# A change to a kernel

A Trainium2 kernel in raw Bass. Each change is traced through the code before it is run; then its result is given, and at the end why.

## The inputs

From the reference program:

~~~python
kernel_name = 'mk_hybrid_d1_jaxref_r4_16d077'
~~~

The reference program's inputs, by name, type and shape:

~~~text
L0_attn_a_x: float32 [16, 512, 512]
L0_attn_a_Wq: float32 [512, 512]
L0_attn_a_Wk: float32 [512, 512]
L0_attn_a_Wv: float32 [512, 512]
L0_attn_a_Wbeta: float32 [16, 512]
L0_attn_a_Wg1: float32 [32, 512]
L0_attn_a_Wg2: float32 [512, 32]
L0_attn_a_g_norm: float32 [512]
L0_attn_a_Wo: float32 [512, 512]
L0_attn_b_Wq: float32 [512, 512]
L0_attn_b_Wk: float32 [128, 512]
L0_attn_b_Wv: float32 [128, 512]
L0_attn_b_memory: float32 [128, 128]
L0_attn_b_memory_norm: float32 [128, 1]
L0_attn_b_memory_weight: float32 [1]
L0_ffn_W: float32 [512, 512]
L0_ffn_b: float32 [512]
L0_ffn_lora_A: float32 [8, 16, 512]
L0_ffn_lora_B: float32 [8, 512, 16]
L0_ffn_gate_w: float32 [8, 512]
L0_ffn_gate_b: float32 [8]
~~~

## The kernel

This version passes the check below. Parts that the changes do not touch are left out, as marked.

~~~python
from contextlib import ExitStack
import concourse.bass as bass
from concourse import mybir
F32 = mybir.dt.float32
F32R = mybir.dt.float32r
ALU = mybir.AluOpType
ACT = mybir.ActivationFunctionType
AX = mybir.AxisListType
P = 128
KT = 4
D = P * KT
H = 16
HD = D // H
HPT = P // HD
SPAN = 256
TS = SPAN // P
C = 64
NB = 32
LN_EPS = 1e-5
EPS = 1e-6
def split3(pe, out, a_hi, a_lo, b_hi, b_lo, first, last):
    pe.matmul(out, a_hi, b_hi, start=first, stop=False)
    pe.matmul(out, a_hi, b_lo, start=False, stop=False)
    return pe.matmul(out, a_lo, b_hi, start=False, stop=last)
def delta_rule_layer(nc, dims, x_in, w_main, w_gb, w_g2, g_norm, ident_in, masks_in, ones_in, out):
    NBATCH, SEQ = dims
    SPB = SEQ // SPAN
    tri_dram = nc.dram_tensor("tri_dram", [TS * 4, H, NB, NB], F32, kind="Internal").ap()
    beta_dram = nc.dram_tensor("beta_dram", [TS * 4, H, NB], F32, kind="Internal").ap()
    inv_dram = nc.dram_tensor("inv_dram", [TS * 4, H, NB, NB], F32, kind="Internal").ap()
    with ExitStack() as ctx:
        def sb(name, shape, dt=F32):
            return ctx.enter_context(nc.sbuf_tensor(name, shape, dt))
        def sem(name):
            return ctx.enter_context(nc.semaphore(name))
        bank = [ctx.enter_context(nc.psum_tensor(f"span_bank{n}", [P, 512], F32)) for n in range(8)]
        BA, BB, BC, BD = bank[0], bank[1], bank[2], bank[3]
        NW = 4
        w_hi = sb("w_hi", [P, NW, KT, D], F32R)
# ... lines 40 to 46 stand in the diff
        head_ones = sb("head_ones", [P, P])
        eps_t = sb("eps_t", [P, 1])
        minus_half = sb("minus_half", [P, TS])
        ln_eps = sb("ln_eps", [P, TS])
        x_sp = sb("x_sp", [P, TS, D])
        x_res = sb("x_res", [P, TS, D])
# ... lines 53 to 56 left out
        x_hi = sb("x_hi", [P, KT, SPAN], F32R)
        x_lo = sb("x_lo", [P, KT, SPAN], F32R)
        sq = sb("sq", [P, KT, SPAN])
        r_norm = sb("r_norm", [P, KT, SPAN])
# ... lines 61 to 73 stand in the diff
        uw = sb("uw", [P, TS, H, 2 * HD])
        gt = sb("gt", [P, 2, TS, KT, HD])
        state = sb("state", [P, SPB * 4 + 1, KT * HD])
        o_hi = sb("o_hi", [P, KT, SPAN], F32R)
        o_lo = sb("o_lo", [P, KT, SPAN], F32R)
        og_both = sb("og_both", [P, 2, KT, SPAN])
        og, og_sq = og_both[:, 0, :, :], og_both[:, 1, :, :]
        rhs2 = og_both[:, :, :, :].rearrange("p c g i -> p (c g i)").rearrange("p (t h e) -> p t h e", t=TS, h=H)
        w_in = sem("w_in"); w_split = sem("w_split"); c_in = sem("c_in"); pool_consts = sem("pool_consts"); dve_consts = sem("dve_consts")
# ... lines 83 to 89 stand in the diff
        gate_proj = sem("gate_proj"); gate_ready = sem("gate_ready")
        ktok = sem("ktok"); rhs_k_ready = sem("rhs_k_ready")
        kk_ready = sem("kk_ready"); tri_ready = sem("tri_ready")
        tri_out = sem("tri_out"); lane_in = sem("lane_in"); inv_ready = sem("inv_ready")
        inv_out = sem("inv_out"); inv_in = sem("inv_in")
        u0_mm = sem("u0_mm"); u0_ready = sem("u0_ready"); p_mm = sem("p_mm"); rhs2_ready = sem("rhs2_ready")
        u1_mm = sem("u1_mm"); uw_ready = sem("uw_ready")
        mw_mm = sem("mw_mm"); qeff_ready = sem("qeff_ready"); gt_mm = sem("gt_mm"); gt_ready = sem("gt_ready")
        chain_mm = sem("chain_mm"); state_ready = sem("state_ready")
        o_mm = sem("o_mm"); og_ready = sem("og_ready"); sq2_ready = sem("sq2_ready"); ms_ready = sem("ms_ready")
        ro_ready = sem("ro_ready"); ogn_ready = sem("ogn_ready"); ohi_ready = sem("ohi_ready"); olo_ready = sem("olo_ready")
        wo_mm = sem("wo_mm"); x2_ready = sem("x2_ready"); x2_stored = sem("x2_stored")
        dve_own = sem("dve_own"); ln_ready = sem("ln_ready"); ln2_ready = sem("ln2_ready"); pool_own = sem("pool_own")
        x_rows = x_in.rearrange("b (s t p) d -> b s p t d", p=P, t=TS)
        out_rows = out.rearrange("b (s t p) d -> b s p t d", p=P, t=TS)
        def at(b, s, per, k):
            return b * (SPB * per) + (s * per + k)
# ... lines 107 to 120 left out
        def _(sp):
            sp.sem_inc(x2_ready, CREDIT)
            sp.sem_inc(x2_stored, STORE_CREDIT)
            for n in range(NW):
                if n:
                    sp.wait_ge(w_split, 2 * n)
# ... lines 127 to 133 stand in the diff
            sp.dma_start(gnorm_half[:, :], g_norm).then_inc(c_in, 16)
# ... lines 135 to 141 stand in the diff
                        i0 = NB * (pb % 2)
                        sp.dma_start(tri_dram[t * 4 + pb].rearrange("h j i -> j h i"),
                                     tri[NB * pb:NB * pb + NB, s, t, :, :, i0:i0 + NB].rearrange("j g e i -> j (g e) i")
                                     ).then_inc(tri_out, 16)
                sp.wait_ge(beta_out, at(b, s, 16, 16))
                sp.dma_start(lane_b[:, :], beta_dram.rearrange("u h i -> (u h) i")).then_inc(lane_in, 16)
                sp.wait_ge(tri_out, at(b, s, 16 * TS * 4, 16 * TS * 4))
                sp.dma_start(lane_t[:, :, :], tri_dram.rearrange("u h j i -> (u h) j i")).then_inc(lane_in, 16)
            def from_lanes(b, s):
                sp.wait_ge(inv_ready, at(b, s, 1, 1))
                sp.dma_start(inv_dram.rearrange("u h j i -> (u h) j i"), lane_t[:, :, :]).then_inc(inv_out, 16)
                sp.wait_ge(inv_out, at(b, s, 16, 16))
                for t in range(TS):
                    for pb in range(4):
                        sp.dma_start(inv_b[NB * pb:NB * pb + NB, t, :, :],
# ... lines 157 to 163 left out
            def begin(first, second, third):
                to_lanes(*first)
                from_lanes(*first)
                to_lanes(*second)
# ... lines 168 to 180 left out
        def _(pool):
# ... lines 182 to 186 left out
            pool.wait_ge(c_in, 80)
# ... lines 188 to 192 left out
            def output_lo(b, s):
                for t in range(TS):
                    cols = slice(P * t, P * t + P)
                    pool.wait_ge(ohi_ready, at(b, s, TS, t + 1))
                    pool.tensor_tensor(o_lo[:, :, cols], og[:, :, cols], o_hi[:, :, cols].bitcast(F32), ALU.subtract).then_inc(olo_ready, 1)
            def begin(first, second, third):
                inverse_std(*first)
                inverse_std(*second)
# ... lines 201 to 210 left out
        def _(act):
            for n in range(NW):
                act.wait_ge(w_in, 16 * (n + 1))
# ... lines 214 to 219 stand in the diff
                act.dma_start(x_sp[:, :, :], x_rows[b % NBATCH, s]).then_inc(x_loaded, 16)
            def turned(b, s):
                for n in range(2):
                    act.wait_ge(xT_ready, at(b, s, 2, n + 1))
                    act.activation(x_hi[:, 2 * n:2 * n + 2, :], (BA, BD)[n][:, :], ACT.Copy).then_inc(xhi_ready, 1)
            def take_k(b, s, n):
                g = slice(2 * n, 2 * n + 2)
                act.wait_ge(kproj, at(b, s, 2, n + 1))
                act.activation(kq[:, g, 0, :], (BC, BD)[n][:, :].rearrange("p (g i) -> p g i", g=2), ACT.Silu).then_inc(ksilu_ready, 1)
                act.wait_ge(ksilu_ready, at(b, s, 2, n + 1))
# ... lines 230 to 239 stand in the diff
                               ACT.Silu).then_inc(q_ready, 1)
            def take_gate(b, s):
                for n in range(2):
                    act.wait_ge(gate_proj, at(b, s, 2, n + 1))
                    act.activation(gate[:, s, 2 * n:2 * n + 2, :], (BA, BB)[n][:, :], ACT.Tanh, scale=0.5).then_inc(gate_ready, 1)
            def k_inverse_norms(b, s):
# ... lines 246 to 248 left out
                for n in range(2):
                    v = r_norm[:, 2 * n:2 * n + 2, :]
                    act.wait_ge(ln_ready, at(b, s, 2, n + 1))
                    act.activation(v, v, ACT.Exp, scale=-0.5).then_inc(rk_ready, 1)
            def take_v(b, s, t):
                act.wait_ge(vproj, at(b, s, TS, t + 1))
                act.activation(rhs[:, s, t, :, 0:HD], (BA, BB)[t][:, :].rearrange("p (h e) -> p h e", h=H),
                               ACT.Copy).then_inc(v_ready, 1)
            def take_k_rows(b, s):
                for t in range(TS):
                    act.wait_ge(ktok, at(b, s, TS, t + 1))
                    act.activation(rhs[:, s, t, :, HD:2 * HD], (BD, BC)[t][:, :].rearrange("p (h e) -> p h e", h=H),
                                   ACT.Copy).then_inc(rhs_k_ready, 1)
            def take_upper(b, s, q):
                t, n = divmod(q, 2)
                act.wait_ge(u0_mm, at(b, s, 2 * TS, q + 1))
                act.activation(uw[:, t, 8 * n:8 * n + 8, :], bank[4 + q][:, :].rearrange("p (h e) -> p h e", h=8),
                               ACT.Copy).then_inc(u0_ready, 1)
            def take_lower(b, s, q):
                t, n = divmod(q, 2)
                act.wait_ge(u1_mm, at(b, s, 2 * TS, q + 1))
                act.activation(uw[:, t, 8 * n:8 * n + 8, :], bank[4 + q][:, :].rearrange("p (h e) -> p h e", h=8),
                               ACT.Copy).then_inc(uw_ready, 1)
            def take_transition(b, s):
                act.wait_ge(gt_mm, at(b, s, 1, 1))
                for half in range(2):
                    act.activation(gt[:, half, :, :, :].rearrange("p t g e -> p (t g e)"), bank[6 + half][:, 0:SPAN],
                                   ACT.Copy, scale=-1.0).then_inc(gt_ready, 1)
# ... lines 277 to 279 left out
            def output_inverse_rms(b, s):
                for n in range(2):
                    act.wait_ge(ms_ready, at(b, s, 2, n + 1))
                    act.activation(og_sq[:, 2 * n:2 * n + 2, :], bank[4 + n][:, :], ACT.Ln, bias=eps_t[:, 0:1],
                                   scale=1.0 / (4 * HD)).then_inc(ln2_ready, 1)
                for n in range(2):
                    v = og_sq[:, 2 * n:2 * n + 2, :]
                    act.wait_ge(ln2_ready, at(b, s, 2, n + 1))
                    act.activation(v, v, ACT.Exp, scale=-0.5).then_inc(ro_ready, 1)
            def output_hi(b, s):
                act.wait_ge(ogn_ready, at(b, s, KT, KT))
                for t in range(TS):
                    act.activation(o_hi[:, :, P * t:P * t + P], og[:, :, P * t:P * t + P], ACT.Copy).then_inc(ohi_ready, 1)
# ... lines 293 to 350 left out
                    take_v(*further, 1)
                    act.preload_act_table_set(SILU_SET)
            def end(now):
                pass
# ... lines 355 to 361 stand in the diff
            def features(out_ap, w, g):
                for k in range(KT):
                    last = split3(pe, out_ap, w_hi[:, w, k, P * g:P * g + P], w_lo[:, w, k, P * g:P * g + P],
                                  x_hi[:, k, :], x_lo[:, k, :], k == 0, k == KT - 1)
                return last
            def turned(b, s, first=False):
                pe.wait_ge(xn_ready, at(b, s, TS, TS))
                if not first:
                    pe.wait_ge(v_ready, at(b, s, TS, -1))
                    pe.wait_ge(rhs_k_ready, at(b, s, TS, 0))
                for n in range(2):
                    for g in range(2):
                        for t in range(TS):
                            k = 2 * n + g
                            last = pe.transpose((BA, BD)[n][:, SPAN * g + P * t:SPAN * g + P * t + P],
                                                xn[:, t, P * k:P * k + P], ident[:, :])
                    last.then_inc(xT_ready, 1)
            def project_k(b, s, n):
                if n == 0:
                    for part in range(2):
                        pe.wait_ge(xhi_ready, at(b, s, 2, part + 1))
                        pe.wait_ge(xlo_ready, at(b, s, 2, part + 1))
                        for g in range(2):
                            for k in (2 * part, 2 * part + 1):
                                for i, (w, x) in enumerate(((w_hi, x_hi), (w_hi, x_lo), (w_lo, x_hi))):
                                    last = pe.matmul(BC[:, SPAN * g:SPAN * g + SPAN], w[:, 0, k, P * g:P * g + P], x[:, k, :],
                                                     start=part == g == k == i == 0, stop=part == 1 and k == KT - 1 and i == 2,
                                                     skip_group_check=True)
                else:
                    for g in range(2):
                        last = features(BD[:, SPAN * g:SPAN * g + SPAN], 0, 2 * n + g)
                last.then_inc(kproj, 1)
            def project_gb(b, s, first=False):
                if not first:
                    pe.wait_ge(v_ready, at(b, s, TS, 0))
                for k in range(KT):
                    last = split3(pe, BB[0:HD + H, 0:SPAN], gb_hi[:, k, :], gb_lo[:, k, :],
                                  x_hi[:, k, :], x_lo[:, k, :], k == 0, k == KT - 1)
                last.then_inc(gb_proj, 1)
            def project_q(b, s, n):
                if n:
                    pe.wait_ge(ksilu_ready, at(b, s, 2, 1))
                for g in range(2):
                    last = features((BA, BC)[n][:, SPAN * g:SPAN * g + SPAN], 1, 2 * n + g)
# ... lines 406 to 413 left out
                pe.wait_ge(sq_ready, at(b, s, 2, n + 1))
                pe.matmul((BD, BC)[n][:, :], head_ones[:, :], sq[:, 2 * n:2 * n + 2, :],
                          start=True, stop=True).then_inc(ss_ready, 1)
# ... lines 417 to 423 stand in the diff
                        pe.wait_ge(x2_ready, at(*behind, TS, CREDIT + TS))
# ... lines 425 to 431 stand in the diff
                for k in range(KT):
                    last = split3(pe, (BA, BB)[t][:, :], x_hi[:, k, P * t:P * t + P], x_lo[:, k, P * t:P * t + P],
                                  w_hi[:, 2, k, :], w_lo[:, 2, k, :], k == 0, k == KT - 1)
# ... lines 435 to 441 left out
            def triangles(b, s, t):
                for e in range(HPT):
                    if t:
                        pe.wait_ge(tri_ready, at(b, s, TS * HPT, e + 1))
                    rows = slice(HD * e, HD * e + HD)
                    for g in range(KT):
                        for half in range(2):
                            i0 = P * t + C * half
                            last = pe.matmul(bank[4 + e][C * half:C * half + C, 2 * C * g:2 * C * g + 2 * C],
                                             kq[rows, g, 0, i0:i0 + C], kq[rows, g, 0:s + 2:s + 1, i0:i0 + C],
# ... lines 452 to 506 left out
            def query_corrections(b, s):
                pe.wait_ge(uw_ready, at(b, s, 2 * TS, 2 * TS))
                for t in range(TS):
                    for h in range(H):
                        g, e = h // HPT, h % HPT
                        for half in range(2):
                            rows = slice(C * half, C * half + C)
# ... lines 514 to 516 left out
            def transitions(b, s):
                for t in range(TS):
                    for h in range(H):
                        g, e = h // HPT, h % HPT
                        c0 = (t * KT + g) * HD
                        for half in range(2):
                            rows = slice(C * half, C * half + C)
# ... lines 524 to 534 left out
            def without_state(b, s):
                pe.wait_ge(gt_ready, at(b, s, 2, 2))
                for t in range(TS):
                    for h in range(H):
                        g, e = h // HPT, h % HPT
                        for half in range(2):
                            rows = slice(C * half, C * half + C)
                            pe.matmul(outer(2 * t + half, h), uw[rows, t, h, 0:HD], tri[rows, s, t, g, e, C:2 * C],
                                      start=t == 0 and g == 0, stop=False, skip_group_check=True)
            def state_inputs(b, s):
                pe.wait_ge(qeff_ready, at(b, s, 2, 2))
                for t in range(TS):
                    for h in range(H):
                        g = h // HPT
                        for half in range(2):
                            rows = slice(C * half, C * half + C)
                            pe.matmul(onward(2 * t + half, h), rhs[rows, s, t, h, HD:2 * HD], uw[rows, t, h, 0:HD],
                                      start=t == 0 and g == 0, stop=False, skip_group_check=True)
            def chain(b, s, c):
# ... lines 554 to 556 left out
                for h in range(H):
                    g, e = h // HPT, h % HPT
                    r = slice(HD * e, HD * e + HD)
                    last = pe.matmul(onward(c, h), gt[r, half, t, g, :],
                                     state[r, 4 * s + c, HD * g:HD * g + HD], start=False, stop=g == KT - 1, skip_group_check=True)
                last.then_inc(chain_mm, 1)
                for h in range(H):
                    g, e = h // HPT, h % HPT
                    r = slice(HD * e, HD * e + HD)
                    last = pe.matmul(outer(c, h), state[r, 4 * s + c, HD * g:HD * g + HD],
# ... lines 567 to 574 left out
                              start=True, stop=True).then_inc(ms_ready, 1)
            def output(b, s, t, further, ahead):
                if further:
                    if t == 0:
                        pe.wait_ge(ksilu_ready, at(*further, 2, 2))
                    else:
                        pe.wait_ge(beta_ready, at(*further, 1, 1))
                elif t == 0:
                    pe.wait_ge(x2_ready, at(b, s, TS, CREDIT))
                    if ahead:
                        pe.wait_ge(rhs_k_ready, at(*ahead, TS, TS))
                        pe.wait_ge(v_ready, at(*ahead, TS, TS))
                pe.wait_ge(ohi_ready, at(b, s, TS, t + 1))
                pe.wait_ge(olo_ready, at(b, s, TS, t + 1))
                for k in range(KT):
                    last = split3(pe, (BD, BB)[t][:, :], o_hi[:, k, P * t:P * t + P], o_lo[:, k, P * t:P * t + P],
                                  w_hi[:, 3, k, :], w_lo[:, 3, k, :], k == 0, k == KT - 1)
                last.then_inc(wo_mm, 1)
            def begin(first, second, third):
                for span in (first, second):
                    turned(*span, first=span is first)
# ... lines 596 to 598 left out
                    project_gb(*span, first=span is first)
# ... lines 600 to 607 left out
                    if span is second:
# ... lines 609 to 661 left out
        def _(dve):
            for n in range(NW):
                dve.wait_ge(w_split, 2 * n + 1)
                dve.tensor_tensor(w_lo[:, n, :, :].rearrange("p k n -> p (k n)"), stage[:, :],
                                  w_hi[:, n, :, :].rearrange("p k n -> p (k n)").bitcast(F32), ALU.subtract).then_inc(w_split, 1)
# ... lines 667 to 672 stand in the diff
            dve.wait_ge(pool_consts, 4)
            own = [0]
            def mark(ins):
# ... lines 676 to 688 left out
            def normalise(b, s, first=False):
                if not first:
# ... lines 691 to 693 left out
                for t in range(TS):
                    dve.tensor_scalar(xn[:, t, :], x_sp[:, t, :], mv[:, t, 0:1], rstd[:, t:t + 1],
                                      ALU.subtract, ALU.mult).then_inc(xn_ready, 1)
            def split_x(b, s):
                for n in range(2):
# ... lines 699 to 704 stand in the diff
                    dve.wait_ge(rk_ready, at(b, s, 2, n + 1))
                    dve.tensor_tensor(kq[:, g, 0, :], kq[:, g, 0, :], r_norm[:, g, :], ALU.mult).then_inc(k_ready, 1)
            def invert(b, s, columns):
                if columns[0] == 1:
# ... lines 709 to 711 left out
                    mark(dve.scalar_tensor_tensor(lane_t[:, :, :], lane_t[:, :, :], -1.0,
                                                  lane_b[:, :].rearrange("p (o i) -> p o i", o=1).to_broadcast([P, NB, NB]),
                                                  ALU.mult, ALU.mult))
                for m in columns:
                    n = NB - 1 - m
                    prod = lane_p[:, 0:m * n].rearrange("p (j i) -> p j i", j=m)
                    dve.wait_ge(dve_own, own[0])
                    mark(dve.tensor_tensor(prod, lane_t[:, 0:m, m:m + 1].to_broadcast([P, m, n]),
                                           lane_t[:, m:m + 1, m + 1:NB].to_broadcast([P, m, n]), ALU.mult))
                    dve.wait_ge(dve_own, own[0])
                    mark(dve.tensor_tensor(lane_t[:, 0:m, m + 1:NB], lane_t[:, 0:m, m + 1:NB], prod, ALU.add))
                if columns[-1] == NB - 2:
                    dve.wait_ge(dve_own, own[0])
                    mark(dve.tensor_tensor(lane_t[:, :, :], lane_t[:, :, :],
                                           lane_b[:, :].rearrange("p (j o) -> p j o", o=1).to_broadcast([P, NB, NB]), ALU.mult))
                    dve.wait_ge(dve_own, own[0])
                    dve.tensor_copy(lane_t[:, :, :].rearrange("p j i -> p (j i)")[:, 0:NB * NB:NB + 1],
# ... lines 729 to 736 left out
            def correct_lower(b, s, q, behind):
# ... lines 738 to 742 left out
                dve.tensor_tensor(rhs2[:, t, hs, :], rhs[:, s, t, hs, :],
                                  bank[4 + q][:, :].rearrange("p (h e) -> p h e", h=8),
                                  ALU.subtract).then_inc(rhs2_ready, 1)
# ... lines 746 to 772 left out
            def add_residual(b, s, t):
                if t == 0:
                    dve.wait_ge(res_loaded, at(b, s, 16, 16))
                dve.wait_ge(wo_mm, at(b, s, TS, t + 1))
                dve.tensor_tensor(x_res[:, t, :], x_res[:, t, :], (BD, BB)[t][:, :], ALU.add).then_inc(x2_ready, 1)
            def begin(first, second, third):
# ... lines 779 to 789 stand in the diff
                normalise(*third)
                invert(*first, range(1, NB - 1))
                clear_marks()
            COLUMNS = dict(split=range(1, 2), product=range(2, 5), under=range(5, 12), queries=range(12, 15), transitions=range(15, 23),
                           inputs=range(23, 26), chain0=range(26, 27), chain1=range(27, 28), chain2=range(28, 29),
                           values=range(29, NB - 1))
            def step(behind, now, ahead, further, beyond):
# ... lines 797 to 805 left out
                correct_lower(*now, 2, behind)
                correct_lower(*now, 3, behind)
                if further:
                    statistics(*beyond)
                invert_ahead("under")
                correct_queries(*now)
                invert_ahead("queries")
# ... lines 813 to 818 stand in the diff
                advance(*now, 0)
                invert_ahead("chain0")
                advance(*now, 1)
                invert_ahead("chain1")
# ... lines 823 to 839 left out
DH = D // (NQ * NKV)
# ... lines 841 to 847 left out
NH = NQ * NKV
SCORE_LAG = 7
# ... lines 850 to 866 left out
def token_layers(nc, dims, x2_in, w_ffn, b_ffn, lora_b, gate_b, w_q, w_kv, mem_aug_in, mem_w_in, ident_in, rank_mask_in, sel_in, head_rows_in, out):
    NBATCH, SEQ = dims
    NT = SEQ // P
    with ExitStack() as ctx:
        def sb(name, shape, dt=F32):
            return ctx.enter_context(nc.sbuf_tensor(name, shape, dt))
        def sem(name):
            return ctx.enter_context(nc.semaphore(name))
# ... lines 875 to 938 left out
        w_in = sem("row_w_in"); w_hi_done = sem("row_w_hi"); w_lo_done = sem("row_w_lo"); c_in = sem("row_c_in")
        pool_consts = sem("row_pool_consts"); mem_consts = sem("mem_consts")
        x_loaded = [sem("row_x_loaded0"), sem("row_x_loaded1")]
        x_stored = sem("row_x_stored")
        of_norm = lambda name: [sem(f"{name}_{f}") for f in ("ffn0", "attn", "ffn1")]
        of_ffn = lambda name: [sem(f"{name}_{f}") for f in ("ffn0", "ffn1")]
        var_ready = of_norm("row_var"); var_eps_ready = sem("row_var_eps"); rstd_ready = of_norm("row_rstd"); xn_ready = of_norm("row_xn")
# ... lines 946 to 950 left out
        q_mm = sem("q_mm"); qhi_ready = sem("row_qhi"); qlo_ready = sem("row_qlo"); qrelu_ready = sem("qrelu_ready"); qexpm_ready = sem("qexpm_ready"); qelu_ready = sem("qelu_ready")
        k_mm = sem("row_k_mm"); khi_ready = sem("row_khi"); klo_ready = sem("row_klo"); v_mm = sem("row_v_mm"); vT_ready = sem("vT_ready")
        vtok_mm = sem("vtok_mm"); v_ready = sem("row_v_ready")
        ksel_mm = sem("ksel_mm"); keven_ready = sem("keven_ready"); kodd_ready = sem("kodd_ready"); qsel_mm = sem("qsel_mm"); qstack_ready = sem("qstack_ready")
        mem_mm = sem("mem_mm"); amem_ready = sem("amem_ready"); amem_added = sem("amem_added")
        max_mm = sem("max_mm"); max_ready = sem("max_ready"); maxT_mm = sem("maxT_mm"); shift_ready = sem("shift_ready"); shift_in = sem("shift_in")
        score_mm = sem("score_mm"); exp_ready = sem("exp_ready"); av_mm = sem("av_mm"); av_ready = sem("av_ready")
        avT_mm = sem("avT_mm"); avn_ready = sem("avn_ready"); adot_added = sem("adot_added"); dve_own = sem("row_dve_own")
        x2_rows = x2_in.rearrange("b (t p) d -> b p t d", p=P)
        out_rows = out.rearrange("b (t p) d -> b p t d", p=P)
        def at(b, per, k):
            return b * per + k
# ... lines 963 to 1008 left out
        def _(sp):
# ... lines 1010 to 1013 left out
            for dst, src in ((mem_aug, mem_aug_in), (mem_w, mem_w_in), (bias_bc, b_ffn), (gate_b_bc, gate_b),
                             (ident2, ident_in)):
                sp.dma_start(dst[:, :], src).then_inc(c_in, 16)
            sp.dma_start(head_rows[:, :, :].rearrange("p h c -> p (h c)"), head_rows_in).then_inc(c_in, 16)
            sp.dma_start(rank_mask[:, :, :].rearrange("p e j -> p (e j)"), rank_mask_in).then_inc(c_in, 16)
# ... lines 1019 to 1043 left out
        def _(pool):
# ... lines 1045 to 1048 left out
            pool.wait_ge(c_in, 112)
# ... lines 1050 to 1093 left out
        def _(act):
            for n, (dst, size) in enumerate(((wf_hi, KT * FW), (lb_hi, D), (wq_hi, KT * D), (wkv_hi, KT * 2 * DKV), (sel, (2 * HP + 2) * P))):
                act.wait_ge(w_in, 16 * (n + 1))
                d2 = dst[:, :] if n == 1 else dst[:, :, :].rearrange("p k n -> p (k n)")
                act.activation(d2, stage[:, 0:size], ACT.Copy).then_inc(w_hi_done, 1)
            act.wait_ge(c_in, 112)
            act.activation(mem_w[:, :], mem_w[:, :], ACT.Tanh, scale=0.5).then_inc(mem_consts, 1)
            def norm_hi(b, f, t):
                act.wait_ge(xT_ready[f], at(b, NT, t + 1))
                act.activation(x_hi[:, :, P * t:P * t + P], ps[:, TURN_BANK[f][t], :].rearrange("p (k i) -> p k i", k=KT),
                               ACT.Copy).then_inc(xhi_ready[f], 1)
            def take_xa(b, f, c, t):
                act.wait_ge((left_mm, right_mm)[c][f], at(b, NT, t + 1))
                act.activation(xa[f][:, t, ER // 2 * c:ER // 2 * (c + 1)],
                               ps[:, (LEFT_BANK[f], RIGHT_BANK[f])[c][t], D // 2:D // 2 + ER // 2], ACT.Copy).then_inc(xa_ready[f], 1)
# ... lines 1109 to 1111 left out
            def take_xat(b, f):
                act.wait_ge(xaT_mm[f], at(b, 1, 1))
                act.activation(xat_hi[:, :], ps[:, XAT_BANK[f], :], ACT.Copy).then_inc(xathi_ready[f], 1)
# ... lines 1115 to 1121 left out
            def attention(b, following):
                def take_q(n):
                    act.activation(q_hi[:, n, :], ps[:, 4 + n, :], ACT.Copy).then_inc(qhi_ready, 1)
# ... lines 1125 to 1130 left out
                def q_pair(m):
                    act.wait_ge(qsel_mm, at(b, NQ * HP, m + 1))
                    act.activation(q_stack[:, m, :], ps[:, (HP + m) % STACK_BANKS, :], ACT.Copy).then_inc(qstack_ready, 1)
# ... lines 1134 to 1145 left out
                for g in range(NH + OUT_LAG):
                    for j in range(2):
                        first = 1 + 2 * g + j
# ... lines 1149 to 1152 left out
                        for m, h, tt in scores_of(g, j):
# ... lines 1154 to 1162 left out
                            act.activation(probs[:, h % PROBS, tt, :], ps[:, m % STACK_BANKS, :], ACT.Exp,
                                           scale=float(DH) ** -0.5).then_inc(exp_ready, 1)
                        quad, i = divmod(g - MAXT_LAG, 4)
                        if j == 1 and i == 0 and 0 <= quad < QUADS:
# ... lines 1167 to 1169 left out
                            act.activation(shift[:, :], ps[0:4, bank_of("maxT", quad), :], ACT.Copy, scale=-1.0).then_inc(shift_ready, 1)
# ... lines 1171 to 1174 left out
                        if (i, j) == (NT - 1, 0) and 0 <= quad < QUADS:
# ... lines 1176 to 1178 left out
                            act.activation(av_sb[:, :], ps[:, 6, :], ACT.Copy).then_inc(av_ready, 1)
                if following:
                    take_xa(following, 0, 0, NT - 1)
            def between(b, following):
# ... lines 1183 to 1201 left out
                if following is not None:
                    act.wait_ge(v_mm, at(following, 1, 1))
                    act.activation(vT, ps[:, V_BANK, :], ACT.Copy).then_inc(vT_ready, 1)
# ... lines 1205 to 1208 left out
                if following is not None:
# ... lines 1210 to 1212 left out
                    act.activation(k_hi[:, :], ps[:, K_BANK, :], ACT.Copy).then_inc(khi_ready, 1)
            in_order(begin, attention, between)
        @block.tensor
        def _(pe):
            pe.wait_ge(w_lo_done, 4)
            pe.wait_ge(w_hi_done, 5)
            pe.wait_ge(c_in, 112)
# ... lines 1220 to 1372 left out
            def attention(b, following):
# ... lines 1374 to 1397 left out
                def maximum(g, st):
# ... lines 1399 to 1404 left out
                    rows = rows_of(kv, g >= SCORE_LAG)
                    pe.matmul(ps[:, bank, :], q_stack[rows, qt, P * st:P * st + P], k_stack[rows, kv, :],
                              start=True, stop=True).then_inc(max_mm, 1)
                def score(m, h, tt):
# ... lines 1409 to 1415 left out
                    rows = rows_of(kv, h != NH - SCORE_LAG)
# ... lines 1417 to 1432 left out
                for g in range(NH + OUT_LAG):
                    for j in range(2):
                        now = scores_of(g, j)
                        first = 1 + 2 * g + j
# ... lines 1437 to 1489 left out
        def _(dve):
            for n, (lo, hi, size) in enumerate(((wf_lo, wf_hi, KT * FW), (lb_lo, lb_hi, D), (wq_lo, wq_hi, KT * D),
# ... lines 1492 to 1494 left out
                dve.tensor_tensor(flat(lo), stage[:, 0:size], flat(hi).bitcast(F32), ALU.subtract).then_inc(w_lo_done, 1)
# ... lines 1496 to 1500 left out
            dve.wait_ge(c_in, 112)
# ... lines 1502 to 1513 left out
            def normalise(b, f, t):
                dve.wait_ge(var_ready[f], at(b, NT, t + 1))
                dve.wait_ge(rstd_ready[f], at(b, NT, t + 1))
                dve.tensor_scalar(xn[f][t], xs[:, b % 2, t, :], mv[:, f, t, 0:1], rstd[:, f, t:t + 1],
                                  ALU.subtract, ALU.mult).then_inc(xn_ready[f], 1)
# ... lines 1519 to 1533 left out
            def norm_lo(b, f, t):
                dve.wait_ge(xhi_ready[f], at(b, NT, t + 1))
                dve.tensor_tensor(x_lo[:, :, P * t:P * t + P], ps[:, TURN_BANK[f][t], :].rearrange("p (k i) -> p k i", k=KT),
                                  x_hi[:, :, P * t:P * t + P].bitcast(F32), ALU.subtract).then_inc(xlo_ready[f], 1)
            def take_left(b, f, t):
# ... lines 1539 to 1543 left out
                dve.tensor_tensor(x2, x2, ps[:, LEFT_BANK[f][t], 0:D // 2], ALU.add).then_inc(left_added[f], 1)
            def take_right(b, f, t):
# ... lines 1546 to 1548 left out
                dve.tensor_tensor(x2, x2, ps[:, RIGHT_BANK[f][t], 0:D // 2], ALU.add).then_inc(right_added[f], 1)
            def gates(b, f):
# ... lines 1551 to 1558 left out
                dve.tensor_tensor(lpf, lgf, lmaxf.rearrange("p (t o) -> p t o", o=1).to_broadcast([P, NT, NE]),
                                  ALU.subtract).then_inc(ldiff_ready[f], 1)
# ... lines 1561 to 1584 left out
            def take_xat(b, f):
                dve.wait_ge(xathi_ready[f], at(b, 1, 1))
                dve.tensor_tensor(xat_lo[:, :], ps[:, XAT_BANK[f], :], xat_hi[:, :].bitcast(F32), ALU.subtract).then_inc(xatlo_ready[f], 1)
# ... lines 1588 to 1607 left out
            def attention(b, following):
                def take_q_lo(n):
                    dve.wait_ge(qhi_ready, at(b, NQ, n + 1))
                    dve.tensor_tensor(q_lo[:, n, :], ps[:, 4 + n, :], q_hi[:, n, :].bitcast(F32), ALU.subtract).then_inc(qlo_ready, 1)
# ... lines 1612 to 1676 left out
            def between(b, following):
# ... lines 1678 to 1710 left out
                if following is not None:
# ... lines 1712 to 1714 left out
                    dve.tensor_tensor(k_lo[:, :], ps[:, K_BANK, :], k_hi[:, :].bitcast(F32), ALU.subtract).then_inc(klo_ready, 1)
            in_order(begin, attention, between)
def kernel(L0_attn_a_x, L0_attn_a_Wq, L0_attn_a_Wk, L0_attn_a_Wv, L0_attn_a_Wbeta, L0_attn_a_Wg1, L0_attn_a_Wg2, L0_attn_a_g_norm,
# ... lines 1718 to 1722 left out
    def by_input(w):
        w = np.asarray(w)
        o, d = w.shape
        return np.ascontiguousarray(w.T.reshape(d // P, P, o).transpose(1, 0, 2).reshape(P, -1))
    def on_all(v):
        v = np.asarray(v).reshape(1, -1)
        return np.ascontiguousarray(np.broadcast_to(v, (P, v.shape[1])))
    j = np.arange(C)
    causal = np.concatenate([j[:, None] < j[None, :], j[:, None] <= j[None, :]], 1).astype(np.float32)
    e = np.arange(NE)
    sel = np.zeros((4, 2, DH, 2, 4, DH), np.float32)
    for kind, parts in enumerate(((0, 2), (1,), (0, 1), (2,))):
        for part in parts:
            sel[kind, :, :, :, part] = np.eye(2 * DH, dtype=np.float32).reshape(2, DH, 2, DH)
    sel = sel.reshape(4, 2 * DH, P).transpose(1, 0, 2)
    q_sel = np.zeros((NKV // 2, 2 * DH, 2, NKV // 2, P), np.float32)
    for pair in range(NKV // 2):
        q_sel[pair, :, :, pair] = sel[:, 0:2]
    sel = np.concatenate([q_sel.reshape(P, NKV * P), np.tile(sel[:, 2:4].reshape(2 * DH, 2 * P), (NKV // 2, 1))], 1)
    row = np.arange(P)
    head_rows = np.stack([np.stack([row // 64 == e, row == 64 * e + 3 * DH], 1) for e in range(2)], 1).astype(np.float32).reshape(P, 4)
    x = np.ascontiguousarray(np.asarray(L0_attn_a_x))
    w_f, lora_a, gate_w = np.asarray(L0_ffn_W), np.asarray(L0_ffn_lora_A).reshape(ER, D), np.asarray(L0_ffn_gate_w)
    arrays = {
# ... lines 1747 to 1753 stand in the diff
        "in_head_ones": np.kron(np.eye(HPT), np.ones((HD, HD))).astype(np.float32),
        "in_w_ffn": by_input(np.concatenate([w_f[:D // 2], lora_a[:ER // 2], gate_w, w_f[D // 2:], lora_a[ER // 2:]], 0)),
        "in_b_ffn": on_all(L0_ffn_b),
        "in_lora_b": np.ascontiguousarray(np.asarray(L0_ffn_lora_B).transpose(0, 2, 1).reshape(ER, D)),
        "in_gate_b": on_all(L0_ffn_gate_b),
        "in_w_q": by_input(L0_attn_b_Wq),
        "in_w_kv": by_input(np.concatenate([np.asarray(L0_attn_b_Wk), np.asarray(L0_attn_b_Wv)], 0)),
        "in_mem_aug": np.concatenate([np.asarray(L0_attn_b_memory), np.asarray(L0_attn_b_memory_norm)], 1),
# ... lines 1762 to 1764 left out
        "in_rank_mask": on_all(e[None, :] < e[:, None]).astype(np.float32),
    }
    arrays = {k: np.ascontiguousarray(v) for k, v in arrays.items()}
# ... lines 1768 to 1772 left out
    delta_rule_layer(nc, dims, a["in_x"], a["in_w_main"], a["in_w_gb"], a["in_w_g2"], a["in_g_norm"], a["in_ident"],
# ... lines 1774 to 1778 left out
~~~

## The check

Each version is built for the chip and then run in the instruction-level simulator with its race detector on. The run must end, and the outputs must be finite and agree with the reference within bounds. A version can fail by a data race, a semaphore race, a deadlock, NaN or inf, wrong values, a read of memory that it has not written, or a refusal by the build. The simulator fills memory that was never written with NaN and refuses most reads of bytes that still belong to an earlier tile.

## Change 1, to the kernel above

~~~diff
--- before.py
+++ after.py
@@ -40,7 +40,7 @@
         w_lo = sb("w_lo", [P, NW, KT, D], F32R)
         gb_hi = sb("gb_hi", [P, KT, HD + H], F32R)
         gb_lo = sb("gb_lo", [P, KT, HD + H], F32R)
-        g2 = sb("g2", [HD, D])
+        g2 = sb("g2", [3 * HD, D], F32R)
         gnorm_half = sb("gnorm_half", [P, KT])
         ident = sb("ident", [P, P])
         masks = sb("masks", [P, 2 * C])
@@ -61,13 +61,14 @@
         xn = r_norm[:, :, :].rearrange("p g i -> p (g i)").rearrange("p (t d) -> p t d", t=TS)
         kq = sb("kq", [P, KT, 1 + SPB, SPAN])
         q_eff = sb("q_eff", [P, KT, SPAN])
-        g1_beta = sb("g1_beta", [HD + H, SPAN])
-        g1, beta_t = g1_beta[0:HD, :], g1_beta[HD:HD + H, :]
+        g1 = sb("g1", [3 * HD, SPAN], F32R)
+        beta_t = sb("beta_t", [H, SPAN])
         gate = sb("gate", [P, SPB, KT, SPAN])
         rhs = sb("rhs", [P, SPB, TS, H, 2 * HD])
         tri = sb("tri", [P, SPB, TS, KT, HPT, 2 * C])
         stage = tri[:, 0, :, :, :, :].rearrange("p t g e i -> p (t g e i)")[:, 0:KT * D]
         lane_t = sb("lane_t", [P, NB, NB])
+        g2_raw = lane_t[0:3 * HD, :, :].rearrange("p j i -> p (j i)")[:, 0:D]
         lane_b = sb("lane_b", [P, NB])
         lane_p = sb("lane_p", [P, NB // 2 * (NB // 2 - 1)])
         inv_b = sb("inv_b", [P, TS, H, NB])
@@ -83,7 +84,7 @@
         x_loaded = sem("x_loaded"); var_ready = sem("var_ready"); rstd_ready = sem("rstd_ready")
         xn_ready = sem("xn_ready"); xT_ready = sem("xT_ready"); xhi_ready = sem("xhi_ready")
         xlo_ready = sem("xlo_ready"); kproj = sem("kproj"); ksilu_ready = sem("ksilu_ready")
-        gb_proj = sem("gb_proj"); g1_ready = sem("g1_ready")
+        gb_proj = sem("gb_proj"); g1_ready = sem("g1_ready"); g1_lo_ready = sem("g1_lo_ready")
         beta_ready = sem("beta_ready"); beta_out = sem("beta_out"); res_loaded = sem("res_loaded")
         qproj = sem("qproj"); q_ready = sem("q_ready"); vproj = sem("vproj"); v_ready = sem("v_ready")
         sq_ready = sem("sq_ready"); ss_ready = sem("ss_ready"); rk_ready = sem("rk_ready"); k_ready = sem("k_ready")
@@ -127,7 +128,7 @@
                 sp.dma_start(stage[:, :], w_main[n]).then_inc(w_in, 16)
             sp.wait_ge(w_split, 2 * NW)
             sp.dma_start(stage[:, 0:KT * (HD + H)], w_gb).then_inc(w_in, 16)
-            sp.dma_start(g2[:, :], w_g2).then_inc(c_in, 16)
+            sp.dma_start(g2_raw, w_g2).then_inc(c_in, 16)
             sp.dma_start(ident[:, :], ident_in).then_inc(c_in, 16)
             sp.dma_start(masks[:, :], masks_in).then_inc(c_in, 16)
             sp.dma_start(head_ones[:, :], ones_in).then_inc(c_in, 16)
@@ -135,7 +136,7 @@
             def to_lanes(b, s):
                 sp.wait_ge(beta_ready, at(b, s, 1, 1))
                 sp.dma_start(beta_dram.rearrange("u h i -> h u i"),
-                             beta_t.rearrange("h (u i) -> h u i", i=NB)).then_inc(beta_out, 16)
+                             beta_t[:, :].rearrange("h (u i) -> h u i", i=NB)).then_inc(beta_out, 16)
                 for t in range(TS):
                     sp.wait_ge(tri_ready, at(b, s, TS * HPT, HPT * (t + 1)))
                     for pb in range(4):
@@ -214,6 +215,8 @@
                 act.activation(w_hi[:, n, :, :].rearrange("p k n -> p (k n)"), stage[:, :], ACT.Copy).then_inc(w_split, 1)
             act.wait_ge(w_in, 16 * (NW + 1))
             act.activation(gb_hi[:, :, :].rearrange("p k n -> p (k n)"), stage[:, 0:KT * (HD + H)], ACT.Copy).then_inc(w_split, 1)
+            act.wait_ge(c_in, 80)
+            act.activation(g2[:, :], g2_raw, ACT.Copy).then_inc(w_split, 1)
             act.wait_ge(pool_consts, 4)
             SILU_SET, LN_EXP_SET = "silu_and_others", "natural_log_exp_and_others"
             def load_x(b, s):
@@ -230,10 +233,12 @@
                 act.activation(sq[:, g, :], kq[:, g, 0, :], ACT.Square).then_inc(sq_ready, 1)
             def take_gb(b, s, first=False):
                 act.wait_ge(gb_proj, at(b, s, 1, 1))
-                act.activation(g1, BB[0:HD, 0:SPAN], ACT.Copy).then_inc(g1_ready, 1)
+                act.activation(g1[0:HD, :], BB[0:HD, 0:SPAN], ACT.Copy).then_inc(g1_ready, 1)
                 if not first:
                     act.wait_ge(beta_out, at(b, s, 16, 0))
-                act.activation(beta_t, BB[HD:HD + H, 0:SPAN], ACT.Tanh, scale=0.5).then_inc(beta_ready, 1)
+                act.activation(beta_t[:, :], BB[HD:HD + H, 0:SPAN], ACT.Tanh, scale=0.5).then_inc(beta_ready, 1)
+                act.wait_ge(g1_ready, at(b, s, 2, 1))
+                act.activation(g1[2 * HD:3 * HD, :], g1[0:HD, :].bitcast(F32), ACT.Copy).then_inc(g1_ready, 1)
             def take_q(b, s, n):
                 act.wait_ge(qproj, at(b, s, 2, n + 1))
                 act.activation(kq[:, 2 * n:2 * n + 2, 1 + s, :], (BA, BC)[n][:, :].rearrange("p (g i) -> p g i", g=2),
@@ -355,7 +360,7 @@
             over_spans(act, begin, step, end)
         @block.tensor
         def _(pe):
-            pe.wait_ge(w_split, 2 * (NW + 1))
+            pe.wait_ge(w_split, 2 * (NW + 2))
             pe.wait_ge(c_in, 80)
             pe.wait_ge(pool_consts, 4)
             pe.wait_ge(dve_consts, 1)
@@ -417,7 +422,8 @@
             def project_gate(b, s, n, behind=None):
                 if n == 0:
                     pe.wait_ge(q_ready, at(b, s, 2, 1))
-                    pe.wait_ge(g1_ready, at(b, s, 1, 1))
+                    pe.wait_ge(g1_ready, at(b, s, 2, 2))
+                    pe.wait_ge(g1_lo_ready, at(b, s, 1, 1))
                 else:
                     pe.wait_ge(beta_ready, at(b, s, 1, 1))
                     if behind:
@@ -425,7 +431,7 @@
                 for g in range(2):
                     f = 2 * n + g
                     last = pe.matmul((BA, BB)[n][:, SPAN * g:SPAN * g + SPAN], g2[:, P * f:P * f + P],
-                                     g1, start=True, stop=True)
+                                     g1[:, :], start=True, stop=True)
                 last.then_inc(gate_proj, 1)
             def project_v(b, s, t):
                 pe.wait_ge(gate_ready, at(b, s, 2, t + 1))
@@ -667,6 +673,9 @@
             dve.wait_ge(w_split, 2 * NW + 1)
             dve.tensor_tensor(gb_lo[:, :, :].rearrange("p k n -> p (k n)"), stage[:, 0:KT * (HD + H)],
                               gb_hi[:, :, :].rearrange("p k n -> p (k n)").bitcast(F32), ALU.subtract).then_inc(w_split, 1)
+            rows = slice(2 * HD, 3 * HD)
+            dve.wait_ge(w_split, 2 * NW + 3)
+            dve.tensor_tensor(g2[rows, :], g2_raw[rows, :], g2[rows, :].bitcast(F32), ALU.subtract).then_inc(w_split, 1)
             dve.wait_ge(c_in, 80)
             dve.tensor_scalar(gnorm_half[:, :], gnorm_half[:, :], 0.5, None, ALU.mult).then_inc(dve_consts, 1)
             dve.wait_ge(dve_consts, 1)
@@ -699,6 +708,9 @@
                     dve.wait_ge(xhi_ready, at(b, s, 2, n + 1))
                     dve.tensor_tensor(x_lo[:, 2 * n:2 * n + 2, :], (BA, BD)[n][:, :].rearrange("p (g i) -> p g i", g=2),
                                       x_hi[:, 2 * n:2 * n + 2, :].bitcast(F32), ALU.subtract).then_inc(xlo_ready, 1)
+            def split_g1(b, s):
+                dve.wait_ge(g1_ready, at(b, s, 2, 1))
+                dve.tensor_tensor(g1[HD:2 * HD, :], BB[0:HD, 0:SPAN], g1[0:HD, :].bitcast(F32), ALU.subtract).then_inc(g1_lo_ready, 1)
             def normalise_k(b, s):
                 for n in range(2):
                     g = slice(2 * n, 2 * n + 2)
@@ -779,11 +791,13 @@
                 statistics(*first)
                 normalise(*first, first=True)
                 split_x(*first)
+                split_g1(*first)
                 statistics(*second)
                 normalise_k(*first)
                 triangles(*first)
                 normalise(*second)
                 split_x(*second)
+                split_g1(*second)
                 statistics(*third)
                 normalise_k(*second)
                 triangles(*second)
@@ -813,6 +827,8 @@
                 if behind:
                     add_residual(*behind, 0)
                 invert_ahead("transitions")
+                if further:
+                    split_g1(*further)
                 if behind:
                     add_residual(*behind, 1)
                 invert_ahead("inputs")
@@ -1747,7 +1763,7 @@
         "in_x": x,
         "in_w_main": np.stack([by_input(w) for w in (L0_attn_a_Wk, L0_attn_a_Wq, L0_attn_a_Wv, L0_attn_a_Wo)]),
         "in_w_gb": by_input(np.concatenate([np.asarray(L0_attn_a_Wg1), np.asarray(L0_attn_a_Wbeta)], 0)),
-        "in_w_g2": np.ascontiguousarray(np.asarray(L0_attn_a_Wg2).T),
+        "in_w_g2": np.ascontiguousarray(np.concatenate([np.asarray(L0_attn_a_Wg2).T] * 3, 0)),
         "in_g_norm": np.ascontiguousarray(np.asarray(L0_attn_a_g_norm).reshape(KT, P).T),
         "in_ident": np.eye(P, dtype=np.float32),
         "in_masks": np.concatenate([causal, causal], 0),
~~~

### Trace

**Step 1. The diff, hunk by hunk.**
- `g2` becomes `[3 * HD, D]`, F32R. HD = 512/16 = 32, so it has 96 rows.
- `g1_beta` splits into `g1` (96 x 256, F32R) and `beta_t` (16 x 256, now from partition 0). `g2_raw` is a view of `lane_t[0:96]`, first 512 columns.
- New semaphore `g1_lo_ready`.
- SP loads `g2_raw` in place of `g2`. The `beta_t` DMA only changes its indexing.
- ACT waits `c_in` 80, copies `g2_raw` to `g2`, and increments `w_split`.
- `take_gb` writes `g1[0:32]`, then `beta_t`, then `g1[64:96]`. `g1_ready` now rises by 2 per span.
- PE's start wait on `w_split` goes from 10 to 12.
- `project_gate(n=0)` waits `g1_ready` 2 per span and `g1_lo_ready`. Its matmul contracts 96 rows.
- DVE rewrites `g2[64:96]` as the low part.
- New `split_g1` reads BB[0:32, 0:256] and `g1[0:32]`, and writes `g1[32:64]`.
- `split_g1` is called twice in `begin`, and in `step` between the two `add_residual` calls.
- The host stacks Wg2.T three times.

**Step 2. Arithmetic.** `g1` rows are hi, lo, hi. `g2` rows are hi, hi, lo. One 96-row contraction gives hi·hi + lo·hi + hi·lo, the same three terms as `split3`. The host array of 96 x 512 matches `g2_raw`.

**Step 3. `w_split` counts.** After four weights the value is 8. ACT's `gb_hi` makes 9. After that, ACT's `g2` copy and DVE's `gb_lo` can land in either order. Can DVE's wait for 2·4+1 = 9 be met by the wrong one? ACT is strict FIFO and `g2` follows `gb_hi`, while `gb_lo` is itself behind the wait, so no. The wait for 2·4+3 = 11 needs all three increments. PE's 12 adds DVE's `g2[rows]` write. SP's printed waits stop at 8.

**Step 4. `lane_t` as staging.** Five `c_in` loads give 80, and both readers of `g2_raw` start after that: ACT through `act.wait_ge(c_in, 80)`, DVE through 11. The next printed writer is SP's `lane_t` load in `to_lanes`, behind `tri_out`, hence behind `tri_ready`, which needs PE's triangles, and PE began only at 12. ACT's and DVE's reads are therefore complete. Pool's early lines are left out, and nothing printed has Pool touching `lane_t`.

**Step 5. Operands.** `g2[rows]`, `g2_raw[rows]` and the output all start at partition 64. `split_g1` has one PSUM and one SBUF input, both from partition 0, and a 32-row output at 32. ACT writes 32 rows at 64 from 0. All starts are quadrant multiples. `g1` and `g2` are both F32R and are written by ACT or DVE into F32R, as `x_hi` and `x_lo` are. N = 256 is under 512. Per partition, `beta_t` adds 1 KiB; a full total cannot be formed.

**Step 6. `g1_ready` and `g1` reuse.** For span index 0, DVE and ACT wait 1 and PE waits 2. For index 1 the values are 3 and 4. Only ACT increments, in order. ACT's next `g1` write needs the next `gb_proj`, and `project_gb` waits for the previous `v_ready`. The printed `project_v` waits `gate_ready`, which follows the gate matmuls. The old `g1` has been read by then.

**Step 7. DVE and ACT both in BB.** After `g1_ready` 1, ACT's Tanh may read BB[32:48] while DVE reads BB[0:32]. Is that a bank conflict? The Trainium skill's PSUM page states that accesses to different 32-partition quadrants of one bank may coincide. These are quadrants 1 and 0, so this is not a collision.

**Step 8. Who overwrites BB after `project_gb`?** DVE is a new, later reader of BB, so each next writer must wait for `g1_lo_ready`.
- `project_gate(n=1)` writes BB. Within a span it follows n=0, which has `pe.wait_ge(g1_lo_ready, at(b, s, 1, 1))`, provided the calls come in that order. That writer is covered.
- `output(b, s, 1, further, ahead)` writes `(BD, BB)[1]`, which is BB. Its waits are `pe.wait_ge(beta_ready, at(*further, 1, 1))`, `ohi_ready` and `olo_ready`.

The second uses `beta_ready(further)` precisely as the sign that `further`'s gb result has left BB. That was true when ACT was the only reader.

**Step 9. Does any wait in `output(t=1)` imply DVE's read?** `beta_ready` comes from ACT's Tanh, which does not depend on `split_g1`. `ohi_ready` and `olo_ready` belong to the span being output. They come from ACT and Pool after that span's `ogn_ready`, not from `split_g1(*further)`.

DVE's order is `add_residual(*behind, 0)`, `invert_ahead("transitions")` (columns 15 to 22, sixteen dependent operations), `split_g1(*further)`, `add_residual(*behind, 1)`. DVE can thus be far from the read when ACT has signalled `beta_ready`. `add_residual(*behind, 1)` follows `split_g1` on DVE, but it consumes the output and does not hold PE back.

**Step 10. Can PE's own order close it?** Only if `project_gate(further, 0)` is issued before `output(behind, 1, further)`. PE's `step` is left out. What is printed: `output` waits on `beta_ready(further)` itself, and `project_gate(n=1)` waits `x2_ready` of `behind` at `CREDIT + TS`. So `output(behind, 1)` lies after `project_gb(further)` and before gate 1. Gate 0 may stand on either side. It also needs `project_q(0)` and `q_ready`, which suggests that it comes late. In that order PE writes all 128 partitions of BB with nothing ordering DVE's read of BB[0:32], a write after read without a wait and a same-quadrant collision.

**Step 11. `begin` and cycles.** In `begin` no output uses BB between gb and the gate, as far as printed. In `step`, `split_g1(further)` needs `g1_ready`, which precedes the `beta_ready` that output 1 needed already, so no new cycle shows.

**Step 12. Weighing.** Setup, counts, operands and arithmetic hold. The one open place is BB: a second reader was added, and the writer `output(t=1)` still waits only for the first. Unless unseen PE order puts gate 0 ahead of it, the detector should report an unordered PE write against DVE's read in the first step that has both `behind` and `further`. The forecast is a data race, with the hidden order as the main doubt.

Verdict before the run: it fails with a data race (chance of passing: 35 in 100).

### Result

The version failed with a data race.

~~~text
PsumBankConflict: PSUM bank conflict (core 0): DVE READ(span_bank1) and the earlier PE WRITE(span_bank1) both use PSUM bank 1, partitions 0-31, and nothing orders them: the earlier instruction is PE instruction #1750 and engine DVE is only synchronized with PE instructions through #1592.
Prior Instruction I-5878 :  PE Matmult out=[dt.float32@span_bank1_set:[[512, 128], [1, 512]]] in=[dt.float32r@w_hi_set+6656:[[8192, 128], [1, 512]], dt.float32r@o_lo_set+384:[[1024, 128], [1, 128]]] start_tensor_calc=False stop_tensor_calc=False tile_size=(128, 128) tile_position=(0, 0) 
Current Instruction I-32586 : DVE TensorTensor wait:S[g1_ready]>=7 out=[dt.float32r@g1_set+8192:[[256, 32], [1, 256]]] in=[dt.float32@span_bank1_set:[[512, 32], [1, 256]], dt.float32@g1_set:[[256, 32], [1, 256]]] op=AluOpType.subtract  update:S[g1_lo_ready]++1
~~~

## Trying a fix

Steps 8 and 9 found this. PE instruction #1750 is a matmul of `output` at t=1 into `span_bank1` (BB). The DVE read is `split_g1` with `g1_ready` at 7, the fourth span. DVE is synchronized with PE only through #1592, and PE never awaits that read.

~~~diff
--- before.py
+++ after.py
@@ -586,4 +586,5 @@
                     else:
                         pe.wait_ge(beta_ready, at(*further, 1, 1))
+                        pe.wait_ge(g1_lo_ready, at(*further, 1, 1))
                 elif t == 0:
                     pe.wait_ge(x2_ready, at(b, s, TS, CREDIT))
~~~

The added wait puts the DVE read before every BB write of `output` at t=1, and `beta_ready` still covers the Tanh. The risk is a cycle, but the message shows DVE reaching `split_g1` with PE needed only through #1592, before this output, and `add_residual(*behind, 1)` comes later on DVE. Counts stay one per span. An unprinted writer of BB or a later hidden fault is the remaining doubt. Chance of passing: 86 in 100.

The patched version passed the check.

The pass confirms that the new wait orders the DVE read before PE's write, without a deadlock; the patched version was not run on a chip. It cures the fault and keeps the whole change. It gives up the overlap of `output` at t=1 with DVE's work up to `split_g1(*further)`. "PE never awaits that read" is false: `project_gate` with n=0 waits for `g1_lo_ready`, though not before this write.

## Why change 1 failed

The rule is the message's: two engines use the same bank and partitions, and nothing orders them. Before the change ACT alone read the gb result in BB, and `beta_ready` followed both its reads, so that wait was enough for `output`.

A chip can go wrong too, if the two accesses meet or come in this order. The Trainium skill's PSUM page has a TensorE write and a VectorE read on one bank and quadrant raise an error with wrong data. Even without overlap, a read that comes after the write takes the low part from output products.

The trace in hindsight. The forecast was right. Step 9 decided it, and it holds: `beta_ready` "does not depend on `split_g1`", and sixteen operations (columns 15 to 22, two each) stand before the read. Step 10 rested on left-out PE order. The result settles it: had `project_gate` n=0 for `further` come before `output` at t=1, PE would already have waited for `g1_lo_ready`, and this pair could not have been unordered. Step 7's doubt, ACT at partitions 32-47 against DVE at 0-31, is not what the message reports. The patched version keeps both accesses and passes the check. Step 4's left-out Pool lines remain unseen, with no fault reported there.

To carry over. When a change adds a reader on another engine to a PSUM bank, check every later writer of that bank: a wait on the old reader's semaphore covers the new one only where the new read is ordered before the increment that the wait counts.
